# A change to a kernel

A Trainium2 kernel in raw Bass. Each change is traced through the code before it is run; then its result is given, and at the end why.

## The inputs

From the reference program:

~~~python
kernel_name = 'mk_xattn_seq_d1_seqx_r2_71ac46'
~~~

The reference program's inputs, by name, type and shape:

~~~text
x: float32 [16, 1024, 512]
ctx_1024: float32 [16, 64, 512]
mask_BxSxS2_ik1: int32 [16, 1024, 64]
L0_xattn_Wq: float32 [512, 1024]
L0_xattn_bq: float32 [1024]
L0_xattn_Wk: float32 [512, 1024]
L0_xattn_bk: float32 [1024]
L0_xattn_Wv: float32 [512, 1024]
L0_xattn_bv: float32 [1024]
L0_xattn_Wo: float32 [1024, 512]
L0_xattn_bo: float32 [512]
L0_xattn_gamma: float32 [512]
L0_xattn_beta: float32 [512]
~~~

## The kernel

This version passes the check below. Parts that the changes do not touch are left out, as marked.

~~~python
from contextlib import ExitStack
import concourse.bass as bass
from concourse import mybir
F32 = mybir.dt.float32
F16 = mybir.dt.float16
BF16 = mybir.dt.bfloat16
I32 = mybir.dt.int32
ALU = mybir.AluOpType
ACT = mybir.ActivationFunctionType
AX = mybir.AxisListType
P = 128
B, T, D = 16, 1024, 512
H, DK, NK = 16, 64, 64
HD = H * DK
HK = H * NK
DC = D // P
NP = HD // P
GB = 2
NG = B // GB
TT = 512
UB = T // TT
UNITS = GB * UB
NU = B * UB
TB = TT // P
KC = GB * NK
GT = NP * DC // 2
UT = NP * GB
QU = 4
FT = GT + UT
SBANKS, GBANKS, OBANKS, RBANKS = 2, 4, 4, 3
EARLY = NP // 2
W_SCALE, CTX_SCALE, X_SCALE = 64.0, 4.0, 4.0
K_SCALE, G_SCALE = 8.0, 16.0
V_SCALE, U_SCALE, P_SCALE = 32.0, 64.0, 1024.0
MASKED = -1.0e30
TINY, LN_EPS = 1e-15, 1e-5
COPIES = 3
def build(nc, xT, x, ctxT, maskT, wk, wqT, wv, wo, bk, bq, bv, bo, gamma, beta,
          sel_sum_d, sel_bc_d, part_d, out):
    scores_d = nc.dram_tensor("scores", (NU - UB, P, NP * TT), F32, kind="Internal").ap()
    u_d = nc.dram_tensor("u_halves", (B, P, NP * 2 * D), F16, kind="Internal").ap()
    with ExitStack() as ctx:
        def sb(name, shape, dt=F32, scope=ctx):
            return scope.enter_context(nc.sbuf_tensor(name, shape, dt))
        s32 = sb("s32", [P, 2, NP, TT])
        sel_sum, sel_bc = sb("sel_sum", [P, NP // 2, 32]), sb("sel_bc", [P, NP, 2, P], BF16)
        least = sb("least", [P, 1])
        score_max, key_max, neg_max = sb("score_max", [P, 1]), sb("key_max", [P, 1]), sb("neg_max", [P, 1])
        scores_phase(nc, xT, ctxT, maskT, wk, wqT, wv, wo, bk, bq, bv, sel_bc_d, scores_d, u_d,
                     s32, sel_bc, score_max, least)
        output_phase(nc, x, scores_d, u_d, bo, gamma, beta, sel_sum_d, part_d, out,
                     s32, sel_sum, sel_bc, score_max, least, key_max, neg_max)
def split_product(pe, out, lhs, rhs, first, last):
    (lhs_hi, lhs_lo), (rhs_hi, rhs_lo) = lhs, rhs
    pe.matmul(out, lhs_hi, rhs_hi, start=first, stop=False)
    pe.matmul(out, lhs_hi, rhs_lo, start=False, stop=False)
    return pe.matmul(out, lhs_lo, rhs_hi, start=False, stop=last)
def add_product(pe, out, lhs, rhs):
    (lhs_hi, lhs_lo), (rhs_hi, rhs_lo) = lhs, rhs
    pe.matmul(out, lhs_hi, rhs_hi, start=False, stop=False, skip_group_check=True)
    pe.matmul(out, lhs_hi, rhs_lo, start=False, stop=False, skip_group_check=True)
    return pe.matmul(out, lhs_lo, rhs_hi, start=False, stop=False, skip_group_check=True)
def project_heads(pe, banks, w_hi, w_lo, ctx_hi, ctx_lo, ready, pairs=range(NP)):
    for p in pairs:
        o = banks[p // 4][:, (p % 4) * KC:(p % 4 + 1) * KC]
        cols = slice(p * P, (p + 1) * P)
        for c in range(DC):
            mm = split_product(pe, o, (w_hi[:, c, cols], w_lo[:, c, cols]),
                               (ctx_hi[:, c, :], ctx_lo[:, c, :]), c == 0, c == DC - 1)
        if p % 4 == 3:
            mm.then_inc(ready, 1)
def rows_of(h):
    return slice(h * DK, (h + 1) * DK)
def of_head(kv, h, rows):
    return kv[rows_of(rows), :, :, h, :].rearrange("r p b k -> r (p b) k")
def projected(kv32, h):
    return kv32[rows_of(h), :, :].rearrange("r p (b k) -> r (p b) k", b=GB)
def split_heads(dve, kv_lo, kv_hi, kv32, scale, done):
    for h in range(2):
        dve.scalar_tensor_tensor(of_head(kv_lo, h, h), projected(kv32, h), scale, of_head(kv_hi, h, h),
                                 ALU.mult, ALU.subtract).then_inc(done, 1)
def fold_head_outputs(pe, bank, kv_hi, kv_lo, wo2, p, b):
    for k, half in enumerate((kv_hi, kv_lo)):
        for h in range(2):
            mm = pe.matmul(bank[rows_of(h), :], half[:, p, b, h, :], wo2[:, p, h, :],
                           start=(k == 0), stop=(k == 1), skip_group_check=True)
    return mm
def scores_phase(nc, xT, ctxT, maskT, wk, wqT, wv, wo, bk, bq, bv, sel_bc_d, scores_d, u_d,
                 s32, sel_bc, score_max, least):
    with ExitStack() as ctx:
        def sb(name, shape, dt=F32):
            return ctx.enter_context(nc.sbuf_tensor(name, shape, dt))
        def sem(name):
            return ctx.enter_context(nc.semaphore(name))
        def bank(name):
            return ctx.enter_context(nc.psum_tensor(name, [P, 512], F32))
# ... lines 97 to 134 left out
        def chunk(i):
            return weights[i // 4][i % 4]
        def weight_parts(i):
            c, w32_i = i % 4, staging(i)
            if i // 4 in (0, 2):
                hi, lo = (wk_hi, wk_lo) if i < 4 else (wv_hi, wv_lo)
                yield hi[:, c, :], lo[:, c, :], w32_i
            else:
                w2 = wq2 if i < 8 else wo2
                for h in range(2):
                    yield (*(w2[rows_of(rows), 2 * c:2 * c + 2, h, :] for rows in (h, 1 - h)),
                           w32_i[rows_of(h), :].rearrange("r (p d) -> r p d", p=2))
        def staging(i):
            if i < 8:
                return s32[:, i // 4, 2 * (i % 4):2 * (i % 4) + 2, :].rearrange("r p t -> r (p t)")
            return w32[:, i % 2, :]
        def w_loaded(i):
            return (w_in[i], 16) if i < 8 else (staged_in[i % 2], 16 * ((i - 8) // 2 + 1))
        split_behind = [{0: 8, 1: 9, 2: 10, 3: 11, 5: 12, 7: 13}, {1: 14, 3: 15}]
        quad_behind = [{}, {6: 0}, {1: 1, 4: 2, 7: 3}, {}]
        def u_tile(g, q, j):
            return g * FT + GT + QU * q + j, QU * q + j
        def u_half(q, j, half):
            return u_out[:, q % 2, j // 2, j % 2, half, :]
        block = ctx.enter_context(nc.Block())
        @block.sync
        def _(sp):
            def load_weight(i):
                if i >= 10:
                    sp.wait_ge(w_lo_done, i - 1)
                sp.dma_start(staging(i), chunk(i)).then_inc(w_loaded(i)[0], 16)
            def load_sel():
                sp.wait_ge(w_lo_done, 16)
                for i in range(2):
                    sp.dma_start(w32[:, i, :], sel_bc_d[i]).then_inc(w_loaded(16 + i)[0], 16)
            def load_ctx(g):
                sp.dma_start(ctx32[:, :, :], ctxT[:, :, bass.ds(g * KC, KC)].rearrange("c p k -> p c k"))\
                  .then_inc(ctx_in, 16)
            def load_x(n, b, u):
                sp.wait_ge(x_lo_done, n + 1)
                sp.dma_start(x32[:, u % 2, :, :],
                             xT[bass.ds(b, 1), :, :, (u % 2) * TT:(u % 2 + 1) * TT]
                             .rearrange("a c p t -> p (a c) t")).then_inc(x_in[u % 2], 16)
            def load_mask(b):
                sp.wait_ge(mask_ready, b + 1)
                for h in range(2):
                    sp.dma_start(mask32[h * NK:(h + 1) * NK, :],
                                 maskT[bass.ds(b, 1), :, :].rearrange("a k t -> (a k) t")).then_inc(mask_in, 16)
            def store_scores(n, u):
                sp.wait_ge(s_masked, (n + 2) * NP)
                sp.dma_start(scores_d[bass.ds(n, 1), :, :].rearrange("a p n -> p (a n)"),
                             s32[:, u % 2, :, :].rearrange("r p t -> r (p t)")).then_inc(s_stored[u % 2], 16)
            def store_u(g, q):
                for b in range(GB):
                    sp.wait_ge(f_lo_done, g * FT + GT + QU * q + 2 * (b + 1) + GBANKS)
                    sp.dma_start(u_d[bass.ds(g * GB + b, 1), :, 4 * q * D:4 * (q + 1) * D].rearrange("a p n -> p (a n)"),
                                 u_out[:, q % 2, b, :, :, :].rearrange("r p k d -> r (p k d)"))\
                      .then_inc(u_stored[q % 2], 16)
# ... lines 193 to 195 left out
            for half, w in enumerate((bk, bv)):
                sp.dma_start(bkv[:, half, :], w).then_inc(small_in, 16)
            sp.dma_start(bq32[:, :], bq).then_inc(small_in, 16)
            for i in range(8):
# ... lines 200 to 203 left out
            def group(g, first, last):
                if first:
                    load_weight(8)
                    load_weight(9)
                load_mask(g * GB + 1)
                if not last:
                    sp.wait_ge(ctx_lo_done, g + 1)
                    load_ctx(g + 1)
                for u in range(UNITS):
                    if not (last and u >= UNITS - 2):
                        load_x(g * UNITS + u + 2, g * GB + (u + 2) // UB, u)
                    if u == 2 and not last:
                        load_mask(g * GB + 2)
                    for i in {0: range(10, 14), 1: range(14, 16)}.get(u, ()) if first else ():
                        load_weight(i)
                    if first and u == 2:
                        load_sel()
                    if u == 1:
                        store_u(g, 0)
                    if u == 2:
                        store_u(g, 1)
                        store_u(g, 2)
                    if not (last and u >= UNITS - UB):
                        store_scores(g * UNITS + u, u)
                    if u == 2:
                        store_u(g, 3)
# ... lines 230 to 237 left out
        def _(pe):
            pe.sem_inc(s_summed, 2 * NP)
            def project_keys(g):
                pe.wait_ge(ctx_lo_done, g + 1)
                pe.wait_ge(kv32_done, 2 * g * NP)
                project_heads(pe, ps_k, wk_hi, wk_lo, ctx_hi, ctx_lo, kv_summed)
            def project_values(g, first):
                pe.wait_ge(c_ready, g + 1)
                if first:
                    pe.wait_ge(w_lo_done, 12)
                project_heads(pe, ps_k, wv_hi, wv_lo, ctx_hi, ctx_lo, kv_summed)
            def bias(g, pairs):
                for p in pairs:
                    for b in range(GB):
                        o = ps_k[0][:, 2 * (GB * p + b):2 * (GB * p + b) + 2]
                        for k, half in enumerate((kv_hi, kv_lo)):
                            mm = pe.matmul(o, half[:, p, b, :, :].rearrange("r h k -> r (h k)"), bq2[:, p, :],
                                           start=(k == 0), stop=(k == 1))
                if p == NP - 1:
                    mm.then_inc(c_summed, 1)
            def fold_q(g, p):
                if p == 0:
                    pe.wait_ge(kv_hi_done, 8 * g + 4)
                    pe.wait_ge(kv_lo_done, 4 * g + 2)
                for i in (2 * p, 2 * p + 1):
# ... lines 263 to 265 left out
                    for j in range(2):
                        cols = slice((2 * dp + j) * P, (2 * dp + j + 1) * P)
                        for h in range(2):
                            for k, half in enumerate((kv_hi, kv_lo)):
                                mm = pe.matmul(tile[:, j, :, h, :], wq2[:, p, h, cols], half[:, p, :, h, :],
                                               start=(k == 0), stop=(k == 1))
                    mm.then_inc(f_summed, 1)
            def fold_o(g, q, first):
                if q == 0:
                    pe.wait_ge(kv_hi_done, 8 * g + 8)
                    pe.wait_ge(kv_lo_done, 4 * g + 4)
                if first:
                    pe.wait_ge(w_lo_done, 13 + q)
                for j in range(QU):
                    i, f = u_tile(g, q, j)
                    pe.wait_ge(f_lo_done, i + 1)
                    fold_head_outputs(pe, ps_f[f % GBANKS], kv_hi, kv_lo, wo2, 2 * q + j % 2, j // 2)\
                        .then_inc(f_summed, 1)
            def scores(g, u, first):
                n, b = g * UNITS + u, u // UB
                pe.wait_ge(x_lo_done, n + 3)
                for p in range(NP):
                    if u == 0 and p < NP - EARLY:
                        fold_q(g, EARLY + p)
                    if u == 0:
                        pe.wait_ge(f_lo_done, g * FT + 2 * p + 2 + GBANKS)
                    pe.wait_ge(s_out, n * NP + p + 1)
                    for c in range(DC):
                        mm = split_product(pe, ps_s[p % SBANKS][:, :],
                                           (g_hi[:, p, c, b, :], g_lo[:, p, c, b, :]),
                                           (x_hi[:, u % 2, c, :], x_lo[:, u % 2, c, :]), c == 0, c == DC - 1)
                    mm.then_inc(s_summed, 1)
                    if p in quad_behind[u]:
                        fold_o(g, quad_behind[u][p], first)
            def group(g, first, last):
                for p in range(EARLY):
                    fold_q(g, p)
                    bias(g, (2 * p, 2 * p + 1))
                for u in range(UNITS):
                    scores(g, u, first)
                    if u == 0:
                        project_values(g, first)
                    if u == 2 and not last:
                        project_keys(g + 1)
# ... lines 310 to 319 left out
        def _(act):
            act.sem_inc(s_out, SBANKS)
            def split_weight(i):
                act.wait_ge(*w_loaded(i))
                for hi, _, w in weight_parts(i):
                    rounded = act.activation(hi, w, ACT.Copy, scale=W_SCALE)
                rounded.then_inc(w_hi_done, 1)
            def split_ctx(g):
                act.wait_ge(ctx_in, 16 * (g + 1))
                if not (isinstance(g, int) and g == 0):
                    act.wait_ge(kv_summed, 4 * g)
                act.activation(ctx_hi[:, :, :], ctx32[:, :, :], ACT.Copy, scale=CTX_SCALE).then_inc(ctx_hi_done, 1)
            def round_x(g, u):
                act.wait_ge(x_in[u % 2], g * (8 * UNITS) + 16 * (u // 2 + 1))
                act.wait_ge(s_summed, (g * UNITS + u + 1) * NP)
                act.activation(x_hi[:, u % 2, :, :], x32[:, u % 2, :, :], ACT.Copy, scale=X_SCALE)\
                   .then_inc(x_hi_done, 1)
            def kv_out(i, half):
                if not (isinstance(i, int) and i == 0):
                    act.wait_ge(kv_lo_done, 2 * i)
                for p in range(NP):
                    if p % 4 == 0:
                        act.wait_ge(kv_summed, 2 * i + p // 4 + 1)
                    act.activation(kv32[:, p, :], ps_k[p // 4][:, (p % 4) * KC:(p % 4 + 1) * KC], ACT.Identity,
                                   bias=bkv[:, half, p:p + 1], scale=1 / (W_SCALE * CTX_SCALE)).then_inc(kv32_done, 1)
            def round_kv(i, scale, other):
                if not other:
                    act.wait_ge(kv32_done, NP * (i + 1))
                for h in range(2):
                    rows = 1 - h if other else h
                    act.activation(of_head(kv_hi, h, rows), projected(kv32, h), ACT.Copy, scale=scale)\
                       .then_inc(kv_hi_done, 1)
            def round_g(g, p):
                if p == 0:
                    act.wait_ge(s_summed, (g * UNITS + 2) * NP)
                for i in (2 * p, 2 * p + 1):
                    dp = i % 2
                    act.wait_ge(f_summed, g * FT + i + 1)
                    act.activation(g_hi[:, p, 2 * dp:2 * dp + 2, :, :].rearrange("r c b k -> r (c b k)"),
                                   ps_f[i % GBANKS][:, :], ACT.Copy, scale=G_SCALE / (W_SCALE * K_SCALE))\
                       .then_inc(f_hi_done, 1)
            def round_u(g, q, first):
                if not (first and q < 2):
                    act.wait_ge(u_stored[q % 2], 32 * (2 * g + q // 2))
                for j in range(QU):
                    i, f = u_tile(g, q, j)
                    act.wait_ge(f_summed, i + 1)
                    act.activation(u_half(q, j, 0), ps_f[f % GBANKS][:, :], ACT.Copy,
                                   scale=U_SCALE / (W_SCALE * V_SCALE)).then_inc(f_hi_done, 1)
            def copy_sel(i):
                act.wait_ge(*w_loaded(16 + i))
                act.activation(sel_bc[:, 4 * i:4 * i + 4, :, :].rearrange("r p t k -> r (p t k)"),
                               w32[:, i, :], ACT.Copy)
            def scores_out(g, u, first, last):
# ... lines 374 to 384 left out
                for p in range(NP):
# ... lines 386 to 389 left out
                    act.activation(s32[:, u % 2, p, :], ps_s[p % SBANKS][:, :], ACT.Identity, bias=c_bias[:, k:k + 1],
                                   scale=1 / (G_SCALE * X_SCALE)).then_inc(s_out, 1)
                    if u == 1 and p < 2:
                        round_kv(2 * g + 1, V_SCALE, p == 1)
# ... lines 394 to 405 left out
            def group(g, first, last):
                for p in range(EARLY):
                    round_g(g, p)
                for u in range(UNITS):
                    scores_out(g, u, first, last)
# ... lines 411 to 426 left out
        def _(dve):
# ... lines 428 to 436 left out
            def split_weight(i):
                dve.wait_ge(w_hi_done, i + 1)
                for hi, lo, w in weight_parts(i):
                    split = dve.scalar_tensor_tensor(lo, w, W_SCALE, hi, ALU.mult, ALU.subtract)
                split.then_inc(w_lo_done, 1)
            def split_ctx(g):
                dve.wait_ge(ctx_hi_done, g + 1)
                dve.scalar_tensor_tensor(ctx_lo[:, :, :], ctx32[:, :, :], CTX_SCALE, ctx_hi[:, :, :],
                                         ALU.mult, ALU.subtract).then_inc(ctx_lo_done, 1)
            def split_x(g, u):
                dve.wait_ge(x_hi_done, g * UNITS + u + 1)
                dve.scalar_tensor_tensor(x_lo[:, u % 2, :, :], x32[:, u % 2, :, :], X_SCALE, x_hi[:, u % 2, :, :],
                                         ALU.mult, ALU.subtract).then_inc(x_lo_done, 1)
            def split_kv(i, scale):
                dve.wait_ge(kv_hi_done, 4 * i + 2)
                split_heads(dve, kv_lo, kv_hi, kv32, scale, kv_lo_done)
            def split_g(g, p):
                for i in (2 * p, 2 * p + 1):
                    dp = i % 2
                    at = lambda a: a[:, p, 2 * dp:2 * dp + 2, :, :].rearrange("r c b k -> r (c b k)")
                    dve.wait_ge(f_hi_done, g * FT + i + 1)
                    dve.scalar_tensor_tensor(at(g_lo), ps_f[i % GBANKS][:, :], G_SCALE / (W_SCALE * K_SCALE), at(g_hi),
                                             ALU.mult, ALU.subtract).then_inc(f_lo_done, 1)
            def split_u(g, q):
                for j in range(QU):
                    i, f = u_tile(g, q, j)
                    dve.wait_ge(f_hi_done, i + 1)
                    dve.scalar_tensor_tensor(u_half(q, j, 1), ps_f[f % GBANKS][:, :], U_SCALE / (W_SCALE * V_SCALE),
                                             u_half(q, j, 0), ALU.mult, ALU.subtract).then_inc(f_lo_done, 1)
            def bias(g):
                dve.wait_ge(c_summed, g + 1)
                dve.wait_ge(s_out, g * UNITS * NP + SBANKS)
                for h in range(2):
                    c = ps_k[0][rows_of(h), 0:2 * NP * GB].rearrange("r (n h) -> r n h", h=2)[:, :, h]
                    scaled = dve.tensor_scalar(c_bias[rows_of(h), :], c, 1 / (W_SCALE * K_SCALE), None, ALU.mult)
                scaled.then_inc(c_ready, 1)
            def mask(g, j):
                b = g * GB + j
                dve.wait_ge(mask_in, 32 * (b + 1))
                dve.tensor_scalar(mask_add[:, j % GB, :], mask32[:, :], -MASKED, MASKED, ALU.mult, ALU.add)\
                   .then_inc(mask_ready, 1)
                dve.wait_ge(mask_ready, b + 2)
                dve.tensor_reduce(mask_min[:, :], mask_add[:, j % GB, :], axis=AX.X, op=ALU.min).then_inc(least_steps, 1)
                dve.wait_ge(least_steps, 2 * b + 2)
                dve.tensor_tensor(least[:, :], least[:, :], mask_min[:, :], ALU.min).then_inc(least_steps, 1)
            def raise_max(k, p):
                dve.wait_ge(s_masked, k + NP)
                dve.wait_ge(max_steps, k + 2)
                dve.tensor_tensor(score_max[:, :], score_max[:, :], tile_max[:, (p + 1) % 2:(p + 1) % 2 + 1],
                                  ALU.max).then_inc(max_steps, 1)
            def mask_scores(g, u, first, last):
                n, j, t0 = g * UNITS + u, u // UB, (u % UB) * TT
                for p in range(NP):
                    if u == 0 and p < NP - EARLY:
                        split_g(g, EARLY + p)
                    dve.wait_ge(s_out, n * NP + p + 1 + SBANKS)
                    raise_max(n * NP + p, p)
                    dve.tensor_tensor_reduce(s32[:, u % 2, p, :], s32[:, u % 2, p, :], mask_add[:, j, t0:t0 + TT],
# ... lines 495 to 510 left out
            def group(g, first, last):
                for p in range(EARLY):
                    split_g(g, p)
                bias(g)
                for u in range(UNITS):
                    mask_scores(g, u, first, last)
            split_ctx(0)
            dve.wait_ge(bq_done, 2)
            for h in range(2):
                dve.scalar_tensor_tensor(bq2[rows_of(1 - h), :, h], bq32[rows_of(h), :], W_SCALE,
                                         bq2[rows_of(h), :, h], ALU.mult, ALU.subtract).then_inc(bq_done, 1)
            dve.wait_ge(zeroed, 1)
            for i in range(8):
# ... lines 524 to 526 left out
            mask(0, 0)
            group(0, True, False)
            with dve.Fori(1, NG - 1) as g:
                group(g, False, False)
            group(NG - 1, False, True)
            raise_max(NU * NP, NP)
def output_phase(nc, x, scores_d, u_d, bo, gamma, beta, sel_sum_d, part_d, out,
                 s32, sel_sum, sel_bc, score_max, least, key_max, neg_max):
    HT = TT // 2
    with ExitStack() as ctx:
        def sb(name, shape, dt=F32):
            return ctx.enter_context(nc.sbuf_tensor(name, shape, dt))
        def sem(name):
            return ctx.enter_context(nc.semaphore(name))
        def bank(name):
            return ctx.enter_context(nc.psum_tensor(name, [P, 512], F32))
        u2 = sb("u2", [P, 2, NP, 2, D], F16)
        p_hi, p_lo = sb("p_hi", [P, 2, NP, TT], F16), sb("p_lo", [P, 2, NP, TT], F16)
        y32 = sb("y32", [P, UNITS, TB, D])
        gamma_b, beta_b, bo_b = sb("gamma_b", [P, D]), sb("beta_b", [P, D]), sb("bo_b", [P, D])
        part = sb("part", [P, 2])
        den = sb("den", [P, HT])
        r_hi, r_mid, r_all = sb("r_hi", [P, HT], BF16), sb("r_mid", [P, HT], BF16), sb("r_all", [P, 2, HT], BF16)
        stats, mean_var = sb("stats", [P, TB, 6]), sb("mean_var", [P, TB, 2])
        var_eps, rstd, shift = sb("var_eps", [P, TB]), sb("rstd", [P, TB]), sb("shift", [P, TB])
        minus_half, ln_eps = sb("minus_half", [P, 1]), sb("ln_eps", [P, 1])
        ps_sum = bank("ps_sum")
        r32, rest = ps_sum[:, HT:2 * HT], ps_sum[:, 0:HT]
        ps_bc = [bank(f"ps_bc{i}") for i in range(RBANKS)]
        ps_o = [bank(f"ps_o{i}") for i in range(OBANKS)]
        sum_in, affine_in, consts_done = sem("sum_in"), sem("affine_in"), sem("consts_done")
        key_max_done, max_local, max_global, max_done = (sem(n) for n in (
            "key_max_done", "max_local", "max_global", "max_done"))
        s_in = [sem(f"s_in{i}") for i in range(2)]
        u_in = [sem(f"u_in{i}") for i in range(2)]
        x_in = [sem(f"xres_in{i}") for i in range(UNITS)]
        exp_done, e_summed = sem("exp_done"), sem("e_summed")
        den_done, r_done, r_hi_done = sem("den_done"), sem("r_done"), sem("r_hi_done")
        rest_done, r_mid_done, r_all_done = sem("rest_done"), sem("r_mid_done"), sem("r_all_done")
        r_spread, p_scaled = sem("r_spread"), sem("p_scaled")
        p_hi_done, p_lo_done = sem("p_hi_done"), sem("p_lo_done")
        o_written = sem("o_written")
        o_summed, y_added, mean_done = sem("o_summed"), sem("y_added"), sem("mean_done")
        eps_added, rstd_done, shift_done = sem("eps_added"), sem("rstd_done"), sem("shift_done")
        normed, scaled, shifted, bo_filled = sem("normed"), sem("scaled"), sem("shifted"), sem("bo_filled")
        y_stored = [sem(f"y_stored{i}") for i in range(UNITS)]
        spread_at = {(0, 2): 0, (0, 5): 1, (1, 0): 2, (1, 3): 3, (1, 6): 4, (2, 1): 5, (2, 4): 6, (2, 7): 7}
        sums_at = (1, 7)
        def tokens(a, b, u):
            t0 = (u % UB) * TT
            return a[bass.ds(b, 1), t0:t0 + TT, :].rearrange("a (n p) d -> p (a n) d", p=P)
        block = ctx.enter_context(nc.Block())
        @block.sync
        def _(sp):
            def load_scores(n, u):
                sp.wait_ge(p_scaled, (n - 1) * NP)
                sp.dma_start(s32[:, u % 2, :, :].rearrange("r p t -> r (p t)"),
                             scores_d[bass.ds(n - UB, 1), :, :].rearrange("a p n -> p (a n)"))\
                  .then_inc(s_in[u % 2], 16)
            def load_x(g, u):
                s = u % UNITS
                sp.wait_ge(y_stored[s], 16 * g + 16 * (u // UNITS) + 16)
                sp.dma_start(y32[:, s, :, :], tokens(x, g * GB + u // UB, u)).then_inc(x_in[s], 16)
            def load_u(half, place):
                sp.dma_start(u2[:, half, :, :, :].rearrange("r p k d -> r (p k d)"),
                             u_d[bass.ds(place, 1), :, :].rearrange("a p n -> p (a n)")).then_inc(u_in[half], 16)
            def store_y(g, u):
                sp.wait_ge(shifted, (g * UNITS + u + 1) * TB)
                sp.dma_start(tokens(out, g * GB + u // UB, u % UNITS), y32[:, u % UNITS, :, :])\
                  .then_inc(y_stored[u % UNITS], 16)
            for i in range(UNITS):
                sp.sem_inc(y_stored[i], 16)
            sp.dma_start(sel_sum[:, :, :], sel_sum_d).then_inc(sum_in, 16)
            sp.dma_start(part[:, :], part_d).then_inc(sum_in, 16)
            load_u(0, B - 1)
            for to, of in ((gamma_b, gamma), (beta_b, beta), (bo_b, bo)):
                sp.dma_start(to[:, :], of.rearrange("(a d) -> a d", a=1).to_broadcast([P, D])).then_inc(affine_in, 16)
            load_x(0, 0)
            load_x(0, 1)
            def group(g, first, last):
                for u in range(UNITS):
                    if not (last and u >= UNITS - 2):
                        load_scores(g * UNITS + u + 2, u)
                        load_x(g, u + 2)
                    if u % UB == 0 and not (last and u == UB):
                        if not (first and u == 0):
                            sp.wait_ge(o_summed, (g * UNITS + u) * TB + 2 * TB)
                        load_u(1 - u // UB, g * GB + u // UB)
                    if not (first and u == 0):
                        store_y(g, u - 1)
            group(0, True, False)
            with sp.Fori(1, NG - 1) as g:
                group(g, False, False)
            group(NG - 1, False, True)
            for t in range(TB):
                sp.wait_ge(shifted, NU * TB - TB + t + 1)
                sp.dma_start(tokens(out, B - 1, UNITS - 1)[:, t, :], y32[:, UNITS - 1, t, :])\
                  .then_inc(y_stored[UNITS - 1], 16)
            for i in range(UNITS - 1):
                sp.wait_ge(y_stored[i], 16 + 16 * NG)
            sp.wait_ge(y_stored[UNITS - 1], 16 + 16 * (NG - 1 + TB))
        @block.tensor
        def _(pe):
            pe.sem_inc(o_summed, 2 * TB)
            def sums(n, s):
                if not (isinstance(n, int) and n == 0):
                    pe.wait_ge(r_all_done, n)
                for i in range(4):
                    if i % 2 == 0:
                        pe.wait_ge(exp_done, 2 * n + i // 2 + 1)
                    for q in range(4):
                        th, p = q // 2, 4 * (q % 2) + i
                        mm = pe.matmul(ps_sum[32 * q:32 * q + 32, 0:HT], sel_sum[:, i, :],
                                       s32[:, s, p, th * HT:(th + 1) * HT],
                                       start=(i == 0), stop=(i == 3), skip_group_check=True)
                mm.then_inc(e_summed, 1)
            def spread(n, s, p):
                if p == 0:
                    pe.wait_ge(r_all_done, n + 1)
                pe.wait_ge(p_lo_done, n * NP + (p + 1 if p >= RBANKS else (2, 3, 1)[p]))
                for th in range(2):
                    mm = pe.matmul(ps_bc[p % RBANKS][:, th * HT:(th + 1) * HT], sel_bc[:, p, th, :], r_all[:, s, :],
                                   start=True, stop=True)
                mm.then_inc(r_spread, 1)
            def unit(g, u, last):
                n, s, b = g * UNITS + u, u % 2, u // UB
                more, more2 = not (last and u == UNITS - 1), not (last and u >= UNITS - 2)
                if u % UB == 0:
                    pe.wait_ge(u_in[b], 16 * g + 16)
                for t in range(TB):
                    pe.wait_ge(bo_filled, n * TB + t + 1)
                    for p in range(NP):
                        if more and (t, p) in spread_at:
                            spread(n + 1, 1 - s, spread_at[t, p])
                        if more2 and (t, p) == sums_at:
                            sums(n + 2, s)
                        if t == 0:
                            pe.wait_ge(p_lo_done, n * NP + p + 1 + RBANKS)
                        cols = slice(t * P, (t + 1) * P)
                        mm = add_product(pe, ps_o[t % OBANKS][:, :], (p_hi[:, s, p, cols], p_lo[:, s, p, cols]),
                                         (u2[:, b, p, 0, :], u2[:, b, p, 1, :]))
                    mm.then_inc(o_summed, 1)
            def group(g, last):
                for u in range(UNITS):
                    unit(g, u, last)
            for o in ps_o:
                mm = pe.matmul(o[:, :], sel_bc[:, 0, 0, :], sel_bc[:, 0:2, :, :].rearrange("r p t k -> r (p t k)"),
                               start=True, stop=True)
            mm.then_inc(o_written, 1)
            pe.wait_ge(sum_in, 32)
            sums(0, 0)
            for p in range(NP):
                spread(0, 0, p)
            sums(1, 1)
            with pe.Fori(0, NG - 1) as g:
                group(g, False)
            group(NG - 1, True)
        @block.scalar
        def _(act):
            def exps(n, u, half):
                if not isinstance(n, int) or n >= UB:
                    act.wait_ge(s_in[u % 2], 8 * n - 8 * (u % 2))
                e = s32[:, u % 2, :, :].rearrange("r (a b) t -> r a b t", a=2)[:, :, 2 * half:2 * half + 2, :]
                act.activation(e, e, ACT.Exp, bias=neg_max[:, 0:1]).then_inc(exp_done, 1)
            def r_first(n):
                act.wait_ge(r_done, n + 1)
                act.activation(r_hi[:, :], r32, ACT.Copy).then_inc(r_hi_done, 1)
            def r_second(n):
                act.wait_ge(rest_done, n + 1)
                act.activation(r_mid[:, :], rest, ACT.Copy).then_inc(r_mid_done, 1)
            def round_p(n, s, p):
                if p == 0:
                    act.wait_ge(o_summed, TB * n + TB)
                act.wait_ge(p_scaled, n * NP + p + 1)
                act.activation(p_hi[:, s, p, :], ps_bc[p % RBANKS][:, :], ACT.Copy).then_inc(p_hi_done, 1)
            def fill(n, t):
                act.wait_ge(y_added, n * TB + t + 1)
                act.activation(ps_o[t % OBANKS][:, :], bo_b[:, :], ACT.Copy, scale=P_SCALE * U_SCALE).then_inc(bo_filled, 1)
            def norm(g, u, t):
                act.wait_ge(shift_done, (g * UNITS + u) * TB + t + 1)
                y = y32[:, u, t, :]
                act.activation(y, y, ACT.Identity, bias=shift[:, t:t + 1], scale=rstd[:, t:t + 1]).then_inc(normed, 1)
            def group(g, last):
                for u in range(UNITS):
                    n, s = g * UNITS + u, (u + 1) % 2
                    more, more2 = not (last and u == UNITS - 1), not (last and u >= UNITS - 2)
                    halves = lambda *ps: [round_p(n + 1, s, p) for p in ps] if more else None
                    halves(0, 1)
                    if more2:
                        exps(n + 2, u, 0)
                    halves(2)
                    if more2:
                        exps(n + 2, u, 1)
                    halves(3)
                    if more:
                        fill(n + 1, 0)
                    norm(g, u, 0)
                    halves(4, 5)
                    if more2:
                        r_first(n + 2)
                    if more:
                        fill(n + 1, 1)
                    norm(g, u, 1)
                    halves(6)
                    if more2:
                        r_second(n + 2)
                    halves(7)
                    if more:
                        fill(n + 1, 2)
                    norm(g, u, 2)
                    if more:
                        fill(n + 1, 3)
                    norm(g, u, 3)
            act.wait_ge(max_done, 1)
            exps(0, 0, 0)
            exps(0, 0, 1)
            exps(1, 1, 0)
            exps(1, 1, 1)
            r_first(0)
            r_second(0)
            act.wait_ge(affine_in, 48)
            act.wait_ge(o_written, 1)
            for p in range(NP):
                round_p(0, 0, p)
                if p % 2 == 1:
                    fill(0, p // 2)
            r_first(1)
            r_second(1)
            with act.Fori(0, NG - 1) as g:
                group(g, False)
            group(NG - 1, True)
        @block.vector
        def _(dve):
            dve.sem_inc(p_lo_done, RBANKS)
            dve.sem_inc(y_added, OBANKS)
            def invert(n):
                dve.wait_ge(e_summed, n + 1)
                dve.tensor_scalar(den[:, :], ps_sum[:, 0:HT], TINY, None, ALU.add).then_inc(den_done, 1)
                dve.wait_ge(den_done, n + 1)
                dve.reciprocal(r32, den[:, :]).then_inc(r_done, 1)
            def second_part(n):
                dve.wait_ge(r_hi_done, n + 1)
                dve.scalar_tensor_tensor(rest, r_hi[:, :], part[:, 0:1], r32, ALU.mult, ALU.add)\
                   .then_inc(rest_done, 1)
            def third_part(n, s):
                dve.wait_ge(r_mid_done, n + 1)
                if not (isinstance(n, int) and n < 2):
                    dve.wait_ge(r_spread, (n - 1) * NP)
                dve.scalar_tensor_tensor(r_all[:, s, :], r_mid[:, :], part[:, 1:2], rest, ALU.mult, ALU.add)\
                   .then_inc(r_all_done, 1)
            def scale_p(n, s, p):
                dve.wait_ge(r_spread, n * NP + p + 1)
                spread = ps_bc[p % RBANKS][:, :]
                dve.tensor_tensor(spread, s32[:, s, p, :], spread, ALU.mult).then_inc(p_scaled, 1)
            def split_p(n, s, p):
                dve.wait_ge(p_hi_done, n * NP + p + 1)
                dve.tensor_tensor(p_lo[:, s, p, :], ps_bc[p % RBANKS][:, :], p_hi[:, s, p, :], ALU.subtract)\
                   .then_inc(p_lo_done, 1)
            def residual(g, u, t):
                n = g * UNITS + u
                k = n * TB + t
                if t == 0:
                    dve.wait_ge(x_in[u], 16 * g + 16)
                dve.wait_ge(o_summed, k + 1 + 2 * TB)
                y = y32[:, u, t, :]
                dve.scalar_tensor_tensor(y, ps_o[t % OBANKS][:, :], 1 / (P_SCALE * U_SCALE), y, ALU.mult, ALU.add)\
                   .then_inc(y_added, 1)
                dve.wait_ge(y_added, k + 1 + OBANKS)
                dve.bn_stats(stats[:, t, :], y)
                dve.drain()
                dve.bn_aggr(mean_var[:, t, :], stats[:, t, :]).then_inc(mean_done, 1)
            def shift_of(g, u, t):
                k = (g * UNITS + u) * TB + t + 1
                dve.wait_ge(rstd_done, k)
                dve.tensor_scalar(shift[:, t:t + 1], mean_var[:, t, 0:1], rstd[:, t:t + 1], -1.0, ALU.mult, ALU.mult)\
                   .then_inc(shift_done, 1)
            def group(g, last):
                for u in range(UNITS):
                    n, s = g * UNITS + u + 1, (u + 1) % 2
                    more, more2 = not (last and u == UNITS - 1), not (last and u >= UNITS - 2)
                    scale = lambda p: scale_p(n, s, p) if more else None
                    split = lambda p: split_p(n, s, p) if more else None
                    scale(0)
                    scale(1)
                    split(0)
                    scale(2)
                    split(1)
                    residual(g, u, 0)
                    scale(3)
                    split(2)
                    shift_of(g, u, 0)
                    scale(4)
                    split(3)
                    if more2:
                        invert(n + 1)
                    residual(g, u, 1)
                    scale(5)
                    split(4)
                    shift_of(g, u, 1)
                    scale(6)
                    split(5)
                    if more2:
                        second_part(n + 1)
                    scale(7)
                    split(6)
                    residual(g, u, 2)
                    if more2:
                        third_part(n + 1, 1 - s)
                    split(7)
                    shift_of(g, u, 2)
                    residual(g, u, 3)
                    shift_of(g, u, 3)
            dve.tensor_scalar(key_max[:, :], least[:, :], -1.0, MASKED, ALU.mult, ALU.add).then_inc(key_max_done, 1)
            dve.wait_ge(key_max_done, 1)
            dve.tensor_tensor(score_max[:, :], score_max[:, :], key_max[:, :], ALU.max).then_inc(max_local, 1)
            dve.wait_ge(max_global, 1)
            dve.tensor_scalar(neg_max[:, :], key_max[:, :], -1.0, None, ALU.mult).then_inc(max_done, 1)
            dve.wait_ge(sum_in, 32)
            invert(0)
            second_part(0)
            third_part(0, 0)
            for p in range(NP):
                scale_p(0, 0, p)
                if p > 0:
                    split_p(0, 0, p - 1)
            split_p(0, 0, NP - 1)
            invert(1)
            second_part(1)
            third_part(1, 1)
            with dve.Fori(0, NG - 1) as g:
                group(g, False)
            group(NG - 1, True)
        @block.gpsimd
        def _(pool):
            pool.wait_ge(max_local, 1)
            pool.partition_all_reduce(key_max[:, :], score_max[:, :], P, bass.bass_isa.ReduceOp.max)\
                .then_inc(max_global, 1)
            pool.memset(minus_half[:, :], -0.5).then_inc(consts_done, 1)
            pool.memset(ln_eps[:, :], LN_EPS).then_inc(consts_done, 1)
            pool.wait_ge(consts_done, 2)
            pool.wait_ge(affine_in, 48)
            def inv_std(g, u, t):
                k = (g * UNITS + u) * TB + t + 1
                pool.wait_ge(mean_done, k)
                pool.tensor_tensor(var_eps[:, t:t + 1], mean_var[:, t, 1:2], ln_eps[:, :], ALU.add)\
                    .then_inc(eps_added, 1)
                pool.wait_ge(eps_added, k)
                pool.tensor_tensor(rstd[:, t:t + 1], var_eps[:, t:t + 1], minus_half[:, :], ALU.pow)\
                    .then_inc(rstd_done, 1)
            def affine(g, u, t):
                k = (g * UNITS + u) * TB + t + 1
                y = y32[:, u, t, :]
                pool.wait_ge(normed, k)
                pool.tensor_tensor(y, y, gamma_b[:, :], ALU.mult).then_inc(scaled, 1)
                pool.wait_ge(scaled, k)
                pool.tensor_tensor(y, y, beta_b[:, :], ALU.add).then_inc(shifted, 1)
            def group(g):
                for u in range(UNITS):
                    for t in range(TB):
                        inv_std(g, u, t)
                        affine(g, u, t)
            with pool.Fori(0, NG) as g:
                group(g)
def kernel(**inputs):
# ... lines 891 to 894 left out
    def columns(v):
        return v.reshape(-1, P).T
    sel_sum = np.zeros((P, NP // 2, 32), np.float32)
    sel_bc = np.zeros((P, NP, 2, P), np.float32)
# ... lines 899 to 925 left out
    for name, v in arrays.items():
        arrays[name] = v = np.ascontiguousarray(v)
        aps[name] = nc.dram_tensor(name + "_in", v.shape, mybir.dt.from_np(v.dtype), kind="ExternalInput").ap()
    out = nc.dram_tensor("out", (B, T, D), F32, kind="ExternalOutput").ap()
# ... lines 930 to 934 left out
~~~

## The check

Each version is built for the chip and then run in the instruction-level simulator with its race detector on. The run must end, and the outputs must be finite and agree with the reference within bounds. A version can fail by a data race, a semaphore race, a deadlock, NaN or inf, wrong values, a read of memory that it has not written, or a refusal by the build. The simulator fills memory that was never written with NaN and refuses most reads of bytes that still belong to an earlier tile. The race detector takes semaphore waits and drains, with what follows from them, as order. Queue order serves between TensorE's matmuls and transposes, except in the row-tile case below; on another engine it does not order a compute instruction's write after an earlier compute instruction's read, whatever the distance. It also counts as data races, when nothing orders them, two engines on one PSUM bank and 32-partition quadrant, reads included; two matmuls from different row tiles of one tiling mode into one bank and quadrant; and two Pool instructions in which different Q7 cores both read or both write the same 16 partitions, the cores being counted from each operand's start partition. A wait on an engine's compute instruction covers its earlier compute instructions. Most reads of SBUF or PSUM bytes last written under another tensor's name are refused, padding included.

## Change 1, to the kernel above

~~~diff
--- before.py
+++ after.py
@@ -27,7 +27,7 @@
 UT = NP * GB
 QU = 4
 FT = GT + UT
-SBANKS, GBANKS, OBANKS, RBANKS = 2, 4, 4, 3
+SBANKS, GBANKS, OBANKS, RBANKS = 2, 4, 3, 4
 EARLY = NP // 2
 W_SCALE, CTX_SCALE, X_SCALE = 64.0, 4.0, 4.0
 K_SCALE, G_SCALE = 8.0, 16.0
@@ -563,15 +563,21 @@
         exp_done, e_summed = sem("exp_done"), sem("e_summed")
         den_done, r_done, r_hi_done = sem("den_done"), sem("r_done"), sem("r_hi_done")
         rest_done, r_mid_done, r_all_done = sem("rest_done"), sem("r_mid_done"), sem("r_all_done")
-        r_spread, p_scaled = sem("r_spread"), sem("p_scaled")
+        r_halves, r_spread, p_scaled = sem("r_halves"), sem("r_spread"), sem("p_scaled")
         p_hi_done, p_lo_done = sem("p_hi_done"), sem("p_lo_done")
         o_written = sem("o_written")
         o_summed, y_added, mean_done = sem("o_summed"), sem("y_added"), sem("mean_done")
         eps_added, rstd_done, shift_done = sem("eps_added"), sem("rstd_done"), sem("shift_done")
         normed, scaled, shifted, bo_filled = sem("normed"), sem("scaled"), sem("shifted"), sem("bo_filled")
         y_stored = [sem(f"y_stored{i}") for i in range(UNITS)]
-        spread_at = {(0, 2): 0, (0, 5): 1, (1, 0): 2, (1, 3): 3, (1, 6): 4, (2, 1): 5, (2, 4): 6, (2, 7): 7}
-        sums_at = (1, 7)
+        spread_at = {(0, 2): 0, (2, 0): 1}
+        sums_at = (1, 5)
+        order = (0, 1, 4, 5, 2, 3, 6, 7)
+        def o_bank(u, t):
+            k = u * TB + t
+            return ps_o[1 if k == UNITS * TB - 1 else k % OBANKS]
+        def o_since(u, t):
+            return {0: 4, 1: 2, 2: 4, UNITS * TB - 1: 2}.get((u * TB + t) % (UNITS * TB), OBANKS)
         def tokens(a, b, u):
             t0 = (u % UB) * TT
             return a[bass.ds(b, 1), t0:t0 + TT, :].rearrange("a (n p) d -> p (a n) d", p=P)
@@ -640,14 +646,21 @@
                                        s32[:, s, p, th * HT:(th + 1) * HT],
                                        start=(i == 0), stop=(i == 3), skip_group_check=True)
                 mm.then_inc(e_summed, 1)
-            def spread(n, s, p):
-                if p == 0:
+            def spread(n, s, half):
+                if half == 0:
                     pe.wait_ge(r_all_done, n + 1)
-                pe.wait_ge(p_lo_done, n * NP + (p + 1 if p >= RBANKS else (2, 3, 1)[p]))
-                for th in range(2):
-                    mm = pe.matmul(ps_bc[p % RBANKS][:, th * HT:(th + 1) * HT], sel_bc[:, p, th, :], r_all[:, s, :],
-                                   start=True, stop=True)
-                mm.then_inc(r_spread, 1)
+                pe.wait_ge(p_lo_done, n * NP + half * RBANKS + RBANKS)
+                for k in range(2):
+                    if k == 1:
+                        pe.wait_ge(r_halves, 2 * n + half + 1)
+                    for j in range(RBANKS):
+                        p, th = order[half * RBANKS + j], (j + k) % 2
+                        q = 2 * th + p // 4
+                        mm = pe.matmul(ps_bc[j][:, th * HT:(th + 1) * HT], sel_bc[32 * q:32 * q + 32, p, th, :],
+                                       r_all[32 * q:32 * q + 32, s, :], start=True, stop=True, skip_group_check=True)
+                    if k == 0:
+                        mm.then_inc(r_halves, 1)
+                mm.then_inc(r_spread, RBANKS)
             def unit(g, u, last):
                 n, s, b = g * UNITS + u, u % 2, u // UB
                 more, more2 = not (last and u == UNITS - 1), not (last and u >= UNITS - 2)
@@ -655,15 +668,15 @@
                     pe.wait_ge(u_in[b], 16 * g + 16)
                 for t in range(TB):
                     pe.wait_ge(bo_filled, n * TB + t + 1)
-                    for p in range(NP):
-                        if more and (t, p) in spread_at:
-                            spread(n + 1, 1 - s, spread_at[t, p])
-                        if more2 and (t, p) == sums_at:
+                    for i, p in enumerate(order):
+                        if more2 and (t, i) == sums_at:
                             sums(n + 2, s)
+                        if more and (t, i) in spread_at:
+                            spread(n + 1, 1 - s, spread_at[t, i])
                         if t == 0:
-                            pe.wait_ge(p_lo_done, n * NP + p + 1 + RBANKS)
+                            pe.wait_ge(p_lo_done, n * NP + i + 1 + RBANKS)
                         cols = slice(t * P, (t + 1) * P)
-                        mm = add_product(pe, ps_o[t % OBANKS][:, :], (p_hi[:, s, p, cols], p_lo[:, s, p, cols]),
+                        mm = add_product(pe, o_bank(u, t)[:, :], (p_hi[:, s, p, cols], p_lo[:, s, p, cols]),
                                          (u2[:, b, p, 0, :], u2[:, b, p, 1, :]))
                     mm.then_inc(o_summed, 1)
             def group(g, last):
@@ -675,8 +688,8 @@
             mm.then_inc(o_written, 1)
             pe.wait_ge(sum_in, 32)
             sums(0, 0)
-            for p in range(NP):
-                spread(0, 0, p)
+            for half in range(2):
+                spread(0, 0, half)
             sums(1, 1)
             with pe.Fori(0, NG - 1) as g:
                 group(g, False)
@@ -694,14 +707,14 @@
             def r_second(n):
                 act.wait_ge(rest_done, n + 1)
                 act.activation(r_mid[:, :], rest, ACT.Copy).then_inc(r_mid_done, 1)
-            def round_p(n, s, p):
-                if p == 0:
+            def round_p(n, s, i):
+                if i == 0:
                     act.wait_ge(o_summed, TB * n + TB)
-                act.wait_ge(p_scaled, n * NP + p + 1)
-                act.activation(p_hi[:, s, p, :], ps_bc[p % RBANKS][:, :], ACT.Copy).then_inc(p_hi_done, 1)
-            def fill(n, t):
-                act.wait_ge(y_added, n * TB + t + 1)
-                act.activation(ps_o[t % OBANKS][:, :], bo_b[:, :], ACT.Copy, scale=P_SCALE * U_SCALE).then_inc(bo_filled, 1)
+                act.wait_ge(p_scaled, n * NP + i + 1)
+                act.activation(p_hi[:, s, order[i], :], ps_bc[i % RBANKS][:, :], ACT.Copy).then_inc(p_hi_done, 1)
+            def fill(n, u, t):
+                act.wait_ge(y_added, n * TB + t + 1 + TB - o_since(u % UNITS, t))
+                act.activation(o_bank(u % UNITS, t)[:, :], bo_b[:, :], ACT.Copy, scale=P_SCALE * U_SCALE).then_inc(bo_filled, 1)
             def norm(g, u, t):
                 act.wait_ge(shift_done, (g * UNITS + u) * TB + t + 1)
                 y = y32[:, u, t, :]
@@ -718,24 +731,28 @@
                     if more2:
                         exps(n + 2, u, 1)
                     halves(3)
-                    if more:
-                        fill(n + 1, 0)
+                    if u < UNITS - 1:
+                        fill(n, u, 3)
                     norm(g, u, 0)
                     halves(4, 5)
                     if more2:
                         r_first(n + 2)
+                    if u == UNITS - 1:
+                        fill(n, u, 3)
                     if more:
-                        fill(n + 1, 1)
+                        fill(n + 1, u + 1, 0)
                     norm(g, u, 1)
                     halves(6)
                     if more2:
                         r_second(n + 2)
                     halves(7)
+                    if u < UNITS - 1:
+                        fill(n + 1, u + 1, 1)
+                    norm(g, u, 2)
+                    if u == UNITS - 1 and more:
+                        fill(n + 1, u + 1, 1)
                     if more:
-                        fill(n + 1, 2)
-                    norm(g, u, 2)
-                    if more:
-                        fill(n + 1, 3)
+                        fill(n + 1, u + 1, 2)
                     norm(g, u, 3)
             act.wait_ge(max_done, 1)
             exps(0, 0, 0)
@@ -748,8 +765,8 @@
             act.wait_ge(o_written, 1)
             for p in range(NP):
                 round_p(0, 0, p)
-                if p % 2 == 1:
-                    fill(0, p // 2)
+                if p % 2 == 1 and p < 2 * OBANKS:
+                    fill(0, 0, p // 2)
             r_first(1)
             r_second(1)
             with act.Fori(0, NG - 1) as g:
@@ -758,7 +775,7 @@
         @block.vector
         def _(dve):
             dve.sem_inc(p_lo_done, RBANKS)
-            dve.sem_inc(y_added, OBANKS)
+            dve.sem_inc(y_added, TB)
             def invert(n):
                 dve.wait_ge(e_summed, n + 1)
                 dve.tensor_scalar(den[:, :], ps_sum[:, 0:HT], TINY, None, ALU.add).then_inc(den_done, 1)
@@ -774,13 +791,14 @@
                     dve.wait_ge(r_spread, (n - 1) * NP)
                 dve.scalar_tensor_tensor(r_all[:, s, :], r_mid[:, :], part[:, 1:2], rest, ALU.mult, ALU.add)\
                    .then_inc(r_all_done, 1)
-            def scale_p(n, s, p):
-                dve.wait_ge(r_spread, n * NP + p + 1)
-                spread = ps_bc[p % RBANKS][:, :]
-                dve.tensor_tensor(spread, s32[:, s, p, :], spread, ALU.mult).then_inc(p_scaled, 1)
-            def split_p(n, s, p):
-                dve.wait_ge(p_hi_done, n * NP + p + 1)
-                dve.tensor_tensor(p_lo[:, s, p, :], ps_bc[p % RBANKS][:, :], p_hi[:, s, p, :], ALU.subtract)\
+            def scale_p(n, s, i):
+                dve.wait_ge(r_spread, n * NP + i + 1)
+                spread = ps_bc[i % RBANKS][:, :]
+                dve.tensor_tensor(spread, s32[:, s, order[i], :], spread, ALU.mult).then_inc(p_scaled, 1)
+            def split_p(n, s, i):
+                dve.wait_ge(p_hi_done, n * NP + i + 1)
+                p = order[i]
+                dve.tensor_tensor(p_lo[:, s, p, :], ps_bc[i % RBANKS][:, :], p_hi[:, s, p, :], ALU.subtract)\
                    .then_inc(p_lo_done, 1)
             def residual(g, u, t):
                 n = g * UNITS + u
@@ -789,9 +807,9 @@
                     dve.wait_ge(x_in[u], 16 * g + 16)
                 dve.wait_ge(o_summed, k + 1 + 2 * TB)
                 y = y32[:, u, t, :]
-                dve.scalar_tensor_tensor(y, ps_o[t % OBANKS][:, :], 1 / (P_SCALE * U_SCALE), y, ALU.mult, ALU.add)\
+                dve.scalar_tensor_tensor(y, o_bank(u, t)[:, :], 1 / (P_SCALE * U_SCALE), y, ALU.mult, ALU.add)\
                    .then_inc(y_added, 1)
-                dve.wait_ge(y_added, k + 1 + OBANKS)
+                dve.wait_ge(y_added, k + 1 + TB)
                 dve.bn_stats(stats[:, t, :], y)
                 dve.drain()
                 dve.bn_aggr(mean_var[:, t, :], stats[:, t, :]).then_inc(mean_done, 1)
@@ -811,28 +829,28 @@
                     split(0)
                     scale(2)
                     split(1)
-                    residual(g, u, 0)
                     scale(3)
                     split(2)
+                    residual(g, u, 0)
+                    split(3)
                     shift_of(g, u, 0)
-                    scale(4)
-                    split(3)
                     if more2:
                         invert(n + 1)
+                    scale(4)
+                    scale(5)
                     residual(g, u, 1)
-                    scale(5)
                     split(4)
-                    shift_of(g, u, 1)
+                    if more2:
+                        second_part(n + 1)
                     scale(6)
                     split(5)
-                    if more2:
-                        second_part(n + 1)
+                    shift_of(g, u, 1)
                     scale(7)
                     split(6)
-                    residual(g, u, 2)
                     if more2:
                         third_part(n + 1, 1 - s)
                     split(7)
+                    residual(g, u, 2)
                     shift_of(g, u, 2)
                     residual(g, u, 3)
                     shift_of(g, u, 3)
@@ -845,11 +863,12 @@
             invert(0)
             second_part(0)
             third_part(0, 0)
-            for p in range(NP):
-                scale_p(0, 0, p)
-                if p > 0:
-                    split_p(0, 0, p - 1)
-            split_p(0, 0, NP - 1)
+            for half in range(2):
+                for i in range(half * RBANKS, (half + 1) * RBANKS):
+                    scale_p(0, 0, i)
+                    if i % RBANKS > 0:
+                        split_p(0, 0, i - 1)
+                split_p(0, 0, i)
             invert(1)
             second_part(1)
             third_part(1, 1)
~~~

### Trace

1. Hunks in order.
   - `OBANKS, RBANKS` become 3, 4.
   - A semaphore `r_halves` is added. `spread_at`, `sums_at`, `order`, `o_bank` and `o_since` set positions and banks.
   - `spread` works per half, in 32-row slices of `sel_bc` and `r_all`, and adds `RBANKS` to `r_spread`.
   - `unit` walks `order`.
   - The PE prologue, `round_p`, `fill`, the ACT schedule, the `y_added` seed, `scale_p`, `split_p`, `residual`, the DVE schedule and the DVE prologue follow suit.

2. Space. The banks are `ps_sum` 1 + `ps_bc` 4 + `ps_o` 3 = 8, which is all of PSUM. No SBUF tensor grows. The output phase has 43 semaphores.

3. Do the row slices hold the right data? `sums` puts pair p, token half th at partitions 32q with `th, p = q // 2, 4 * (q % 2) + i`, so q = 2·th + p//4. The new `q = 2 * th + p // 4` is the same. The fill of `sel_bc` is left out, but only quadrant q holds the reciprocals for (p, th). Operands start at 0/32/64/96 on both sides and are bf16. The Trainium skill's page on TensorE allows those row starts.

4. Do two row tiles meet in one bank? For half 0, p = 0, 1, 4, 5.
   - k=0: bank 0 q0, bank 1 q2, bank 2 q1, bank 3 q3.
   - k=1: bank 0 q2, bank 1 q0, bank 2 q3, bank 3 q1.
   
   Each pass has one matmul per bank. Between the passes stands `pe.wait_ge(r_halves, 2 * n + half + 1)`, raised by the last matmul of k=0, which covers the earlier ones. For n=0 the values are 1 and 2; for n=5, 11 and 12. Half 1 uses p = 2, 3, 6, 7 with the same q pattern. `start=True` clears bits but not the other column half, and nothing accumulates in `ps_bc`.

5. Bank reuse in `ps_bc`. `p_lo_done` is seeded with 4. Half 0 waits for 8n+4, all splits of unit n−1; half 1 waits for 8n+8, splits 0 to 3 of unit n. Scale, round and split on one bank chain through `p_scaled` and `p_hi_done`. PE therefore never writes a bank still being read. `add_product` waits for 8n+i+5, which is split i, and `order[i]` is the slice both sides use.

6. `mm.then_inc(r_spread, RBANKS)` adds 4. Can a scale run early? Scales 0 to 3 wait for 8n+1..8n+4 and are met at 8n+4; scales 4 to 7 at 8n+8. `third_part(n)` waits for 8(n−1), so both halves of unit n−2 have read `r_all[:, s]`. The Trainium skill's overview gives an increment of 1 as the rule for compute semaphores. No printed line shows a builder refusal of 4, so this stays a residual doubt.

7. Bank map of `ps_o` over 16 tiles: 0 1 2 0 1 2 0 1 2 0 1 2 0 1 2 1. Distances to the previous use are: k=0 four (k=12), k=1 two (k=15), k=2 four (k=14), k=15 two (k=13), others three. `o_since` gives exactly that. With seed 4, residual k' leaves `y_added` at k'+5. The fill wait k+5−since equals it for k' = k−since. First trip: k=0,1,2 wait for 1, 4, 3, met by the seed; k=3 waits for 5, residual 0.

8. Does `bo_filled` keep its meaning? The ACT prologue fills tiles 0, 1, 2 (`p < 2 * OBANKS`). Each unit then fills (n,3), (n+1,0), (n+1,1), (n+1,2), for u=3 too. The order is k = 3, 4, 5, 6, ascending. The last unit fills only (n,3). All three banks were set by the `o_written` matmuls, and no later start clears them, so accumulation on the bias holds.

9. Deadlock, middle unit m. PE tile (m,0) needs a fill from ACT iteration m−1. Its `spread` half 0 needs `third_part(m+1)` and the splits of m, all from DVE iteration m−1. DVE then runs scales 0 to 3, splits 0 to 2, residual 0, split 3; ACT runs rounds 0 to 3 and fill (m,3), which needs residual 0. Tile (m,1) needs only fill (m,1), so `sums(m+2)` at (1,5) runs after both exps. DVE `invert(m+2)` waits for it. `spread` half 1 at (2,0) needs split 3, which precedes `invert`. No cycle appears.

10. Second half of the unit. Scales 4 and 5 come before residual 1, so ACT's `halves(4, 5)` does not wait on it. `r_first` follows `invert`. Fill (m+1,0) needs residual 1. Of ACT's work after `norm(0)`, split 4, `second_part`, scale 6, split 5 and `shift_of(1)` need only rounds 4, 5 and `r_first`, all ahead of `norm(1)`. Then rounds 6, `r_second` and 7 feed split 6, `third_part` and split 7. Fill (m+1,1) needs residual 2, and `halves(7)` is already issued. Fill (m+1,2) needs residual 3, which follows `shift_of(2)`, served by Pool after `norm(1)`.

11. Group boundary, u=3. Fill (3,3) needs residual 13, so it sits after `halves(4, 5)`; PE has tile (3,1) by then. Fill k=0 needs residual 12. Fill k=1 needs residual 15, thus tile (3,3), already filled; it stands after `norm(2)`, which `shift_of(2)` frees. Fill k=2 needs 14. In the last unit the scales vanish and residual 1 follows `shift_of(0)`; fill (3,3) is reached after `norm(0)`.

12. Prologue. PE half 1 waits for `p_lo_done` 8, which needs split 3. The DVE loop ends each half with `split_p(0, 0, i)`, i=3 then 7, before scale 4. ACT's fills there wait only on the seed.

13. Moved DVE code, write after read.
   - `den` and r32 are protected through `r_hi_done` and `r_mid_done` of the previous round.
   - `ps_sum` passes strictly between engines by `e_summed`, `r_done`, `r_hi_done`, `rest_done`, `r_mid_done` and `r_all_done`.
   - `mean_var[:, 0]` of the next unit follows `rstd_done` for t=3, which Pool gives after `normed` for t=2, after `shift_of(0)`.
   - `shift` of the last unit: Pool's `inv_std` follows `affine(…,3)`, hence every earlier norm.
   - `bn_stats` waits for k+1+TB, matching the seed 4.
   - `round_p` still waits for `o_summed` 4n+4 before replacing `p_hi` of unit n−2.

14. Reads of new memory. `ps_bc3` is written in both column halves before `r_spread` rises. `s32` reload waits for all eight scales. Nothing stale is read.

15. Weighing. Every suspicion closed by count. The riskiest access is the second row tile into one `ps_bc` bank, closed by `pe.wait_ge(r_halves, 2 * n + half + 1)`. The increment of 4 is the leftover doubt. The forecast is that the version will pass.

Verdict before the run: it passes the check (chance of passing: 85 in 100).

### Result

The version passed the check. It also gave the right result on a Trainium2 chip.

## Why change 1 passed

A near version deadlocked:

~~~text
DeadlockException: Deadlock detected!
simulate(): machine quiescent with 9 timeline(s) still parked — deadlock:
  Core 0: DVE waits for ACT, ACT waits for DVE.
  The program has branches, so an instruction said to be still to come may never run.
  Core 0: DVE is stuck at I-7269 (TensorTensor, kernel.py:801): p_hi_done (Sem168) is 14 and must be >= 15. ACT I-6691 (Activation, kernel.py:714) adds 1 on each pass of its loop, and ACT is stuck in that loop at I-6741; 55 more instructions would add to it.
[cut]
~~~

From that version to this one:

~~~diff
--- before.py
+++ after.py
@@ -845,7 +845,7 @@
                     scale(6)
                     split(5)
+                    shift_of(g, u, 1)
                     scale(7)
                     split(6)
-                    shift_of(g, u, 1)
                     if more2:
                         third_part(n + 1, 1 - s)
~~~

The pass rests most narrowly on the mutual order of DVE and ACT inside one unit of the output phase. ACT runs `norm(g, u, 1)`, which waits on `shift_done` from `shift_of(g, u, 1)`, and only then `halves(6)`. DVE's `split(6)` waits on `p_hi_done` from that round 6. So `shift_of(g, u, 1)` has to stand ahead of `split(6)`. The passing version puts it after `split(5)`, whose round stands in `halves(4, 5)`, before `norm(g, u, 1)`.

The near version had it after `split(6)`. DVE then waited for round 6, while ACT stood at the norm that needs the shift behind that split. The message fits: `p_hi_done` is 14 and must be >= 15. `split_p` waits for `n * NP + i + 1`, which is 15 at n=1, i=6, in the first group's u=0. The message places DVE at a TensorTensor; that ACT's I-6741 is `norm(g, u, 1)` is likely, since its line is not shown. The rule comes from the code's waits and the in-order queues of both engines.

The new row tiles are the other risk: within a pass each `ps_bc` bank gets one row tile, and `pe.wait_ge(r_halves, 2 * n + half + 1)` separates the passes.

The trace in hindsight. The forecast was right. Step 10 decided it: of ACT's work after `norm(0)`, `shift_of(1)` needs "only rounds 4, 5 and `r_first`, all ahead of `norm(1)`", which is the very order the near version broke. Step 4 closed the row-tile risk, and step 7 the rotation over three banks; its waits 1, 4, 3 and 5 recount correctly, as do the 43 semaphores of step 2. Step 3 rested partly on the left-out fill of `sel_bc`; the correct result settles it for these inputs. The open doubt of step 6, `r_spread` raised by `RBANKS` at once, is settled by the passing build and the chip run.

To carry over. When instructions are reordered on one of two in-order engines that feed each other, check that each producer stands before any wait which the other engine can satisfy only after consuming that product, here `shift_of(g, u, 1)` before `split(6)`.
